# A change to a kernel

A Trainium2 kernel in raw Bass. Each change is traced through the code before it is run; then its result is given, and at the end why.

## The inputs

The reference program's inputs, by name, type and shape:

~~~text
x: float32 [64, 64, 1024]
itok_B_3_7: int32 [64]
itok_B_4_50: int32 [64]
L0_cond_A: float32 [8, 1024, 16]
L0_cond_B: float32 [8, 16, 1024]
L0_ffn_W_base: float32 [1024, 1024]
L0_ffn_b_base: float32 [1024]
L0_ffn_lora_A: float32 [16, 8, 1024]
L0_ffn_lora_B: float32 [16, 1024, 8]
L0_ffn_router_W: float32 [16, 1024]
L0_ffn_router_b: float32 [16]
L0_ffn_domain_prior: float32 [16]
L0_ffn_active: int32 [4]
L1_cond_A: float32 [64, 1024, 16]
L1_cond_B: float32 [64, 16, 1024]
L1_ffn_W: float32 [1024, 1024]
L1_ffn_b: float32 [1024]
L1_ffn_A: float32 [4, 8, 1024]
L1_ffn_Bm: float32 [4, 1024, 8]
L1_ffn_Wr: float32 [4, 1024]
~~~

## The kernel

This version passes the check below. Parts that the changes do not touch are left out, as marked.

~~~python
from contextlib import ExitStack
import concourse.bass as bass
from concourse import mybir
F32 = mybir.dt.float32
F32R = mybir.dt.float32r
BF16 = mybir.dt.bfloat16
I32 = mybir.dt.int32
ALU = mybir.AluOpType
ACT = mybir.ActivationFunctionType
AX = mybir.AxisListType
P = 128
D = 1024
KT = D // P
SEQS = 64
LEN = 64
RANK = 16
GROUP = 8
STEPS = SEQS // GROUP
TOK = GROUP * LEN
HALF = TOK // 2
HSEQ = GROUP // 2
HR_ = HSEQ * RANK
ADAPT0 = 8
EXP = 4
ER = 8
LR = EXP * ER
FC = EXP * (ER + 1)
# ... lines 28 to 30 left out
TT = TOK // P
SLOT = KT * RANK
PACK = KT * (2 * ER + 1) + 2
SLOTS = 2 * CH
WIDE = D + FC
WIDE_PARTS = ((slice(0, 384), 0), (slice(768, WIDE), 1), (slice(384, 768), 2))
F_PART = 1
F_AT = D - 768
QUARTERS = (2, 3, 0, 1)
# ... lines 40 to 47 stand in the diff
        def sb(name, shape, dt=F32):
            return ctx.enter_context(nc.sbuf_tensor(name, shape, dt))
        def split(name, shape):
            return sb(name + "_hi", shape, F32R), sb(name + "_lo", shape, F32R)
        def sem(name):
            return ctx.enter_context(nc.semaphore(name))
# ... lines 54 to 58 left out
        x_second = tuple(nc.alloc_sbuf_tensor_at(f"x_second_{n}", [P, KT, HALF], F32R,
                                                 offset=xraw1_at + i * KT * HALF * 4)
# ... lines 61 to 69 left out
        w1s_at = nc.sbuf_base
        w1s = (w1s_hi, sb("w1s_lo", [P, KT, WIDE], F32R))
        a0_plain = nc.alloc_sbuf_tensor_at("a0_plain", [P, KT, ADAPT0 * RANK], F32, offset=a1s_at)
        w0_plain = nc.alloc_sbuf_tensor_at("w0_plain", [P, KT, WIDE], F32, offset=w1s_hi_at)
# ... lines 74 to 109 stand in the diff
        a0raw = a0_plain[:].rearrange("p k n -> p (k n)")
# ... lines 111 to 117 stand in the diff
        exp1_raw = cm[:, 0:KT * FC].rearrange("p (k c) -> p k c", c=FC)
        ps_p, ps_s, ps_z, ps_h, ps_t = (bank(n) for n in ("ps_p", "ps_s", "ps_z", "ps_h", "ps_t"))
        ps_d = [bank(f"ps_d{i}") for i in range(3)]
        ids_in, ident_in, marks_in, exp0_in, exp1_sem, rows_in, a0_in = (
            sem(n) for n in ("ids_in", "ident_in", "marks_in", "exp0_in", "exp1_in", "rows_in", "a0_in"))
        w0_in = [sem(f"w0_in{i}") for i in range(KT)]
        w1_in = [sem(f"w1_in{i}") for i in range(KT)]
        x_in_sem = [sem(f"x_in{i}") for i in range(CH)]
        x0_in = [sem(f"x0_in{i}") for i in range(CH)]
        gathered = sem("gathered")
        first_gathered = [sem(f"first_gathered{i}") for i in range(2)]
        stored = [sem(f"stored{i}") for i in range(CH)]
        init_done = sem("init_done")
        small_hi, small_lo, rows_hi, rows_lo, w1_hi, w1_lo = (
# ... lines 132 to 145 stand in the diff
        z_sum, q_done, qm_done, c1_done, c1_hi, c1_lo = (
            sem(n) for n in ("z_sum", "q_done", "qm_done", "c1_done", "c1_hi", "c1_lo"))
        d_done, d_out = sem("d_done"), sem("d_out")
# ... lines 149 to 165 left out
        def after_step(eng, signal, count):
            if not (isinstance(count, int) and count == 0):
                eng.wait_ge(signal, count)
        @block.sync
        def _(sp):
# ... lines 171 to 179 left out
            def gather(picks, seqs, signal=gathered):
                for b in seqs:
                    n0, n1 = picks[b]
                    sp.dma_start(b0raw[:, b, :],
                                 b0_tab[bass.ds(n0, 1)].rearrange("a p n -> p (a n)")).then_inc(signal, 16)
                    sp.dma_start(abraw[:, b, :, :].rearrange("p a n -> p (a n)"),
                                 ab1_tab[bass.ds(n1, 1)].rearrange("a p n -> p (a n)")).then_inc(signal, 16)
# ... lines 187 to 225 left out
            for i in range(CH - 1):
                sp.wait_ge(stored[i], 16 * STEPS)
            sp.wait_ge(stored[CH - 1], 16 * (STEPS - 1 + KC))
        @block.tensor
        def _(pe):
            def product(acc, left, right, first=True, final=True):
                (lh, ll), (rh, rl) = left, right
                pe.matmul(acc, lh, rh, start=first, stop=False, skip_group_check=True)
                pe.matmul(acc, lh, rl, start=False, stop=False, skip_group_check=True)
                return pe.matmul(acc, ll, rh, start=False, stop=final, skip_group_check=True)
            def stacked(acc, high, low, right, first=True, final=True):
                n = right.shape[-1]
                pe.matmul(acc, high, right.rearrange("p a n -> p (a n)"), start=first, stop=False,
                          skip_group_check=True)
                return pe.matmul(acc[:, 0:n], low, right[:, 0, :], start=False, stop=final,
                                 skip_group_check=True)
            def part(pair, *index):
                return tuple(t[index] for t in pair)
            ALL = slice(None)
            def wide_product(n, adapters, weights, k):
                cols, at = WIDE_PARTS[n]
                return product(ps_d[at][:, 0:cols.stop - cols.start], part(adapters, ALL, k, ALL),
                               part(weights, ALL, k, cols), k == 0, k == KT - 1)
            def project(g, half):
                first = isinstance(g, int) and g == 0
# ... lines 251 to 254 left out
                for kc in range(CH):
# ... lines 256 to 261 left out
                    for k in range(KC * kc, KC * (kc + 1)):
                        cols = tuple(t[:, k, 2 - 2 * half:4 - 2 * half, :].rearrange("p a n -> p (a n)")
                                     for t in bst)
                        mm = product(ps_p[:, half * HALF:(half + 1) * HALF], cols, part(source, ALL, k, ALL),
                                     k == 0, k == KT - 1)
# ... lines 267 to 273 stand in the diff
            stay_busy(9)
            pe.wait_ge(a0_in, 16)
            for k in range(KT):
# ... lines 277 to 279 left out
            pe.wait_ge(exp0_in, 16 * EXP)
            for k in range(KT):
                mm = plain(ps_d[2][:, 0:FC], a0_plain[:, k, :], exp0_zl[:, :, k, :], k)
            mm.then_inc(m0_done, 1)
            stay_busy(7)
            def turn_m0():
                for banks, m0 in (((ps_s, ps_t), m0s[0]), ((ps_z, ps_h), m0s[1])):
                    for k in range(KT):
                        mm = pe.transpose(banks[k // 4][:, (k % 4) * P:(k % 4 + 1) * P],
                                          m0[:, k * P:(k + 1) * P].bitcast(F32), ident[:])
                    mm.then_inc(m0t_done, 1)
# ... lines 291 to 296 stand in the diff
            pe.wait_ge(small_lo, 3)
            def body(g, par, last):
                after_step(pe, h_sum, 2 * g)
                for k in range(KT):
                    high, low = (t[:, k, 1:3, :].rearrange("p a n -> p (a n)") for t in bst)
                    mm = stacked(ps_h[:, 0:2 * HC], high, low, hr[:, k, :, :],
# ... lines 303 to 413 stand in the diff
            def copy(dst, src):
                return act.activation(dst, src, ACT.Copy)
            def split_x(g, par, half, chunks=range(CH)):
                n = 2 * g + half
                for i in chunks:
                    act.wait_ge(x_in_sem[i], 16 * g)
                    act.wait_ge(x_used, CH * n + (i + 1 - CH))
                    copy(xs[0][:, KC * i:KC * (i + 1), :],
                         xraw[par][:, KC * i:KC * (i + 1), half * HALF:(half + 1) * HALF]).then_inc(x_hi, 1)
            def split_b(g, quarters=QUARTERS):
                if not (isinstance(g, int) and g == 0):
                    act.wait_ge(gathered, 16 * 2 * GROUP * g)
                for q in quarters:
                    copy(b_quarter(bst[0], q), b_raw(q)).then_inc(b_hi, 1)
            def split_a(g):
# ... lines 429 to 442 stand in the diff
            act.wait_ge(bias_step, 1)
            act.activation(cb[:, 1, :], cb[:, 0, :], ACT.Ln).then_inc(ln_done, 1)
            act.wait_ge(ln_done, 1)
            act.activation(ex[:, 0, :], cb[:, 1, :], ACT.Exp)
            act.wait_ge(exp1_sem, 32)
            copy(exp1_hi, exp1_raw).then_inc(small_hi, 1)
# ... lines 449 to 456 stand in the diff
                    for n in range(2):
                        copy(m0s[0][:, n * TOK:(n + 1) * TOK], ps_d[n][:]).then_inc(m0_hi, 1)
                    copy(f0s[:, 0, :], ps_d[2][:, 0:FC]).then_inc(m0_hi, 1)
                act.wait_ge(x0_in[i], 16)
# ... lines 461 to 466 stand in the diff
            split_a(0)
            for k in range(KT):
                act.wait_ge(w1_in[k], 16)
                copy(w1s[0][:, k, 0:D], w1raw[k]).then_inc(w1_hi, 1)
                if k == 1:
                    for n, (dst, banks) in enumerate(((hr_hi, (ps_s, ps_t)), (hr_lo, (ps_z, ps_h)))):
                        act.wait_ge(m0t_done, n + 1)
                        for h in range(2):
                            copy(dst[:, 4 * h:4 * h + 4, 0:P], banks[h][:].rearrange("p (k n) -> p k n", n=P)
# ... lines 476 to 486 stand in the diff
                    cols, at = WIDE_PARTS[n]
                    width = min(cols.stop, D) - cols.start
                    act.wait_ge(m1_done, 3 * g + n + 1)
# ... lines 490 to 515 stand in the diff
                if not last:
                    split_x(g + 1, 1 - par, 0, range(CH) if first else [2, 3])
                wide_high(2)
                if first:
                    split_b(g + 1, QUARTERS[2:4])
                if not last:
                    split_x(g + 1, 1 - par, 1, [0])
                act.wait_ge(c1_done, 2 * g + 1)
                for half in range(2):
# ... lines 525 to 539 stand in the diff
            def low(dst, whole, high):
# ... lines 541 to 553 stand in the diff
                for half in range(2):
# ... lines 555 to 566 stand in the diff
                    dve.wait_ge(b_hi, 4 * g + n + 1)
                    low(b_quarter(bst[1], q), b_raw(q), b_quarter(bst[0], q)).then_inc(b_lo, 1)
            def split_second_x(g, par, chunks):
                for i in chunks:
# ... lines 571 to 580 stand in the diff
                hr_hi[:, :, P:P + LR].rearrange("p k (e r) -> p e k r", e=EXP)).then_inc(small_lo, 1)
            dve.wait_ge(ln_done, 1)
            dve.tensor_tensor(cb[:, 0, :], cb[:, 1, :], exp0_routerb, ALU.add).then_inc(bias_step, 1)
            dve.wait_ge(small_hi, 3)
# ... lines 585 to 597 stand in the diff
                        cols = slice(n * TOK, (n + 1) * TOK)
                        dve.wait_ge(m0_hi, n + 1)
# ... lines 600 to 608 stand in the diff
                        xraw[0][:, KC * i:KC * (i + 1), half * HALF:(half + 1) * HALF],
                        dst[0][:, KC * i:KC * (i + 1), :]).then_inc(x_first_lo, 1)
            split_b(0)
            dve.wait_ge(a_hi, 1)
            low(a1s[1][:].rearrange("p k (b r) -> p b k r", b=GROUP), a_raw,
                a1s[0][:].rearrange("p k (b r) -> p b k r", b=GROUP)).then_inc(a_lo, 1)
            for k in range(KT):
# ... lines 616 to 634 stand in the diff
                    cols, at = WIDE_PARTS[n]
                    width = min(cols.stop, D) - cols.start
# ... lines 637 to 652 stand in the diff
                    dve.tensor_reduce(zs, ps_z[:, 0:TT * 2 * FC].rearrange("p (j a e c) -> p j e c a", j=TT,
                                                                           a=2, e=EXP),
                                      AX.X, ALU.add).then_inc(z_sum, 1)
                    dve.wait_ge(z_sum, 2 * g + layer + 1)
                    logits = zs[:, :, :, ER]
                    if layer == 0:
                        dve.tensor_tensor(lg[:], logits, cb[:, 0:1, :].to_broadcast([P, TT, EXP]), ALU.add
# ... lines 660 to 669 stand in the diff
                    dve.wait_ge(exp_done, 2 * g + layer + 1)
                    dve.tensor_reduce(rs[:, 0, :], ex[:], AX.X, ALU.add).then_inc(sm_step, 1)
                    dve.wait_ge(sm_step, at + 4)
                    dve.reciprocal(rs[:, 1, :], rs[:, 0, :]).then_inc(sm_step, 1)
                    dve.wait_ge(sm_step, at + 5)
                    dve.scalar_tensor_tensor(out=lg[:], in0=ex[:], scalar=2.0,
                                             in1=rs[:, 1, :].rearrange("p (j a) -> p j a", a=1)
# ... lines 677 to 694 stand in the diff
                if first:
                    split_b(g + 1, (0, 1))
# ... lines 697 to 711 stand in the diff
                if not last:
                    split_second_x(g + 1, 1 - par, [0, 1, 2])
                if last:
                    wide_low(2)
                softmax(1)
                if not last:
                    wide_low(2)
# ... lines 719 to 734 stand in the diff
            def low(dst, whole, high):
                return pool.tensor_tensor(dst, whole, high.bitcast(F32), ALU.subtract)
# ... lines 737 to 746 left out
            pool.dma_start(ident[:], identity).then_inc(ident_in, 16)
            pool.wait_ge(ids_in, 16)
            experts = nc.values_load_multi_w_load_instructions(
                ids[0:1, bass.ds(2 * SEQS, EXP)], (mybir.EngineType.Pool,), min_val=0, max_val=15)[1]
            for e, n in enumerate(experts):
                pool.dma_start(exp0_raw[:, e, :], exp0[bass.ds(n, 1)].rearrange("a p n -> p (a n)")
# ... lines 753 to 765 stand in the diff
            def body(g, par, last):
                if not last:
# ... lines 768 to 770 left out
def kernel(x, itok_B_3_7, itok_B_4_50, L0_cond_A, L0_cond_B, L0_ffn_W_base, L0_ffn_b_base, L0_ffn_lora_A,
# ... lines 772 to 784 left out
    rows = np.arange(P)
    seq_of_row, seq_of_col = rows % HR_ // RANK, np.arange(HALF) // LEN
    marks = np.concatenate([
        seq_of_row[:, None] == seq_of_col[None, :],
        np.where(rows[:, None] % RANK == rows[None, :] % RANK, rows[None, :] // RANK, -2),
    ], axis=1).astype(mybir.dt.np(BF16))
# ... lines 791 to 825 left out
~~~

## The check

Each version is built for the chip and then run in the instruction-level simulator with its race detector on. The run must end, and the outputs must be finite and agree with the reference within bounds. A version can fail by a data race, a semaphore race, a deadlock, NaN or inf, wrong values, a read of memory that it has not written, or a refusal by the build. The simulator fills memory that was never written with NaN and refuses most reads of bytes that still belong to an earlier tile.

## Change 1, to the kernel above

~~~diff
--- before.py
+++ after.py
@@ -40,8 +40,7 @@
 EPS = 1e-12
 L1ROWS = (slice(0, HR_), slice(HR_, P))
 L0ROWS = (slice(HR_, P), slice(0, HR_))
-E0ROWS = (slice(HR_, HR_ + LR), slice(0, LR))
-E1ROWS = (slice(HR_ + LR, P), slice(LR, 2 * LR))
+ELO = slice(2 * LR, 3 * LR)
 def two_layer_adapter_lora(nc, x_in, id0_row, all_ids, a0, b0_tab, ab1_tab, w0, w1, exp0, exp0_rows,
                            exp1_in, exp1_rows, bias, identity, marks, out):
     with ExitStack() as ctx:
@@ -74,36 +73,42 @@
         w1_plain = nc.alloc_sbuf_tensor_at("w1_plain", [P, KT, WIDE], F32, offset=w1s_at)
         m0s = split("m0s", [P, D])
         hr = sb("hr", [P, KT, 2, HC], F32R)
-        m1x_hi = sb("m1x_hi", [P, 2, D], F32R)
-        m1x_lo_at = nc.sbuf_base
-        m1x = (m1x_hi, sb("m1x_lo", [P, 2, D], F32R))
-        rows_plain = nc.alloc_sbuf_tensor_at("rows_plain", [P, D], F32, offset=m1x_lo_at)
-        k1 = split("k1", [P, TOK])
-        k2 = split("k2", [P, TOK])
-        c0s = split("c0s", [P, TOK])
+        res_at = nc.sbuf_base
+        res = sb("res", [P, 2, 2, D], F32R)
+        rows_plain = nc.alloc_sbuf_tensor_at("rows_plain", [P, D], F32, offset=res_at)
+        erows = sb("erows", [P, D], F32R)
+        cf_at = nc.sbuf_base
+        cf = sb("cf", [P, 2, TOK], F32R)
+        exp0_plain = nc.alloc_sbuf_tensor_at("exp0_plain", [P, EXP * PACK], F32, offset=cf_at)
+        ce_hi = sb("ce_hi", [P, TOK], F32R)
+        ce_lo = sb("ce_lo", [P, TOK], F32R)
+        cm_at = nc.sbuf_base
         cm = sb("cm", [P, TOK])
-        sel = sb("sel", [P, 2, P], F32R)
+        idi, idf, bia = (nc.alloc_sbuf_tensor_at(n, [P, 2, STEPS], dt, offset=cm_at + (KT * FC + 16 * i) * 4)
+                         for i, (n, dt) in enumerate((("idi", I32), ("idf", F32), ("bia", F32))))
+        pick_at = nc.sbuf_base
+        pick = sb("pick", [P, P], F32R)
+        sel = nc.alloc_sbuf_tensor_at("sel", [P, P], F32, offset=pick_at)
         hsb = sb("hsb", [P, 2, P])
         hb = hsb[:, 1, LR:LR + 1]
-        hts = tuple(t[:, 0:P] for t in c0s)
-        hls = split("hls", [P, 2, P])
+        ht = sb("ht", [P, 2, P], F32R)
+        htx = sb("htx", [P, 2, 2, P], F32R)
+        he = sb("he", [P, P], F32R)
         f0s = sb("f0s", [P, 2, FC], F32R)
+        f0x = sb("f0x", [P, 2, 2, FC], F32R)
         f1s = sb("f1s", [P, 2, 2, FC], F32R)
-        lp = sb("lp", [P, TT * P + HR_])
+        lp = sb("lp", [P, (TT + 1) * HR_])
         lg = sb("lg", [P, TT, EXP])
-        mx = sb("mx", [P, TT])
-        ex = sb("ex", [P, TT, EXP])
         rs = sb("rs", [P, 2, TT])
+        mx, ex = rs[:, 0, :], lg
         ident = sb("ident", [P, P])
-        mark = sb("mark", [P, HALF + P], BF16)
-        mask = mark[:, 0:HALF].rearrange("p (a t) -> p a t", a=1).to_broadcast([P, 2, HALF])
-        adapter_of = mark[:, HALF:]
-        idi = sb("idi", [P, 2, STEPS], I32)
-        idf = sb("idf", [P, 2, STEPS])
+        mark = nc.alloc_sbuf_tensor_at("mark", [P, HALF], BF16, offset=cm_at + (KT * FC + 48) * 4)
+        same_seq = sb("same_seq", [P, HSEQ], BF16)
+        mask = same_seq[:].rearrange("p (b t) -> p b t", t=1).to_broadcast([P, HSEQ, LEN])
+        adapter_of = sb("adapter_of", [P, P], BF16)[:]
         ids = sb("ids", [1, 2 * SEQS + EXP], I32)
-        cb = sb("cb", [P, 2, EXP])
-        bia = sb("bia", [P, 2, KT])
-        bsum = sb("bsum", [P, KT])
+        own_id, bsum = lp[:, TT * HR_:TT * HR_ + STEPS], lp[:, TT * HR_ + STEPS:TT * HR_ + STEPS + KT]
+        cb = lp[:, TT * HR_ + 16:TT * HR_ + 16 + 2 * EXP].rearrange("p (a e) -> p a e", a=2)
         hr_hi, hr_lo = hr[:, :, 0, :], hr[:, :, 1, :]
         exp1_hi, exp1_lo = (w[:, :, D:WIDE] for w in w1s)
         zs = hsb[:].rearrange("p a n -> p (a n)")[:, 0:TT * FC].rearrange("p (j e c) -> p j e c", j=TT, e=EXP)
@@ -111,7 +116,7 @@
         w0raw = [w0_plain[:, k, 0:D] for k in range(KT)]
         rows_raw = rows_plain[:]
         w1raw = [w1_plain[:, k, 0:D] for k in range(KT)]
-        exp0_raw = lp[:, 0:EXP * PACK].rearrange("p (e n) -> p e n", e=EXP)
+        exp0_raw = exp0_plain[:].rearrange("p (e n) -> p e n", e=EXP)
         exp0_zl = exp0_raw[:, :, 0:KT * (ER + 1)].rearrange("p e (k c) -> p e k c", k=KT)
         exp0_cols = exp0_raw[:, :, KT * (ER + 1):PACK - 2].rearrange("p e (k r) -> p e k r", k=KT)
         exp0_routerb, exp0_prior = exp0_raw[:, :, PACK - 2], exp0_raw[:, :, PACK - 1]
@@ -132,14 +137,17 @@
             sem(n) for n in ("small_hi", "small_lo", "rows_hi", "rows_lo", "w1_hi", "w1_lo"))
         m0_done, m0_hi, m0_lo, m0t_done, m0t_copied = (
             sem(n) for n in ("m0_done", "m0_hi", "m0_lo", "m0t_done", "m0t_copied"))
+        sel_turned, pick_ready, f0_picked, f0x_ready, m0_picked, m0x_ready, htx_done, htx_ready = (
+            sem(n) for n in ("sel_turned", "pick_ready", "f0_picked", "f0x_ready", "m0_picked", "m0x_ready",
+                             "htx_done", "htx_ready"))
         x_first_lo = sem("x_first_lo")
         bias_step, ln_done = sem("bias_step"), sem("ln_done")
         x_hi, x_lo, x_lo_dve, x_used = (sem(n) for n in ("x_hi", "x_lo", "x_lo_dve", "x_used"))
         b_hi, b_lo, a_hi, a_lo = (sem(n) for n in ("b_hi", "b_lo", "a_hi", "a_lo"))
-        cm_done, c0_hi, c0_lo, sel_built, sel_done = (
-            sem(n) for n in ("cm_done", "c0_hi", "c0_lo", "sel_built", "sel_done"))
-        k1_hi, k1_lo, h_done, h_sum, h_copied, ht_done, ht_hi, ht_lo = (
-            sem(n) for n in ("k1_hi", "k1_lo", "h_done", "h_sum", "h_copied", "ht_done", "ht_hi", "ht_lo"))
+        cm_done, c0_hi, c0_lo, sel_built = (
+            sem(n) for n in ("cm_done", "c0_hi", "c0_lo", "sel_built"))
+        h_done, h_sum, ht_done, ht_hi, ht_lo = (
+            sem(n) for n in ("h_done", "h_sum", "ht_done", "ht_hi", "ht_lo"))
         m1_done, m1_hi, m1_lo, f1_lo = (sem(n) for n in ("m1_done", "m1_hi", "m1_lo", "f1_lo"))
         z_done, sm_step, exp_done, alpha_done, l_done, t_done, l_hi, l_lo = (
             sem(n) for n in ("z_done", "sm_step", "exp_done", "alpha_done", "l_done", "t_done", "l_hi", "l_lo"))
@@ -267,7 +275,7 @@
                     mm.then_inc(x_used, 1)
             def stay_busy(count):
                 for _ in range(count):
-                    pe.matmul(ps_z[:], k2[0][:, 0:P], k2[1][:], start=True, stop=True, skip_group_check=True)
+                    pe.matmul(ps_z[:], ce_hi[:, 0:P], ce_hi[:], start=True, stop=True, skip_group_check=True)
             def plain(acc, left, right, k):
                 return pe.matmul(acc, left, right, start=k == 0, stop=k == KT - 1, skip_group_check=True)
             pe.wait_ge(init_done, 1)
@@ -291,6 +299,22 @@
             pe.wait_ge(ident_in, 16)
             pe.wait_ge(m0_lo, 2)
             turn_m0()
+            def turn_sel(g, to):
+                pe.wait_ge(sel_built, g + 1)
+                pe.transpose(to, sel[:], ident[:]).then_inc(sel_turned, 1)
+            def pick_f0(g, to):
+                pe.wait_ge(pick_ready, g + 1)
+                pe.matmul(to, pick[:], f0s[:].rearrange("p a n -> p (a n)"), start=True, stop=True,
+                          skip_group_check=True).then_inc(f0_picked, 1)
+            def pick_m0(chunk, to):
+                cols = slice(chunk * HALF, (chunk + 1) * HALF)
+                for n in range(2):
+                    mm = pe.matmul(to[:, n * HALF:(n + 1) * HALF], pick[:], m0s[n][:, cols], start=True,
+                                   stop=True, skip_group_check=True)
+                mm.then_inc(m0_picked, 1)
+            pe.wait_ge(m0_lo, 3)
+            turn_sel(0, ps_d[0][:, 0:P])
+            pick_f0(0, ps_d[1][:, 0:2 * FC])
             project(0, 0)
             project(0, 1)
             pe.wait_ge(m0t_copied, 4)
@@ -303,111 +327,131 @@
                                  k == 0, k == KT - 1)
                 mm.then_inc(h_done, 1)
                 first = isinstance(g, int) and g == 0
-                def selected():
-                    pe.wait_ge(sel_built, 2 * g + 2)
-                    pe.wait_ge(c0_lo, g + 1)
-                    after_step(pe, c1_done, 2 * g)
-                    for half in range(2):
-                        cols = slice(half * HALF, (half + 1) * HALF)
-                        pe.matmul(ps_s[:, cols], sel[:, half, :], c0s[0][:, cols], start=True, stop=False,
-                                  skip_group_check=True)
-                        mm = pe.matmul(ps_s[:, cols], sel[:, half, :], c0s[1][:, cols], start=False, stop=True,
-                                       skip_group_check=True)
-                    mm.then_inc(sel_done, 1)
                 def wide(n, chunks=range(KT)):
                     for k in chunks:
                         mm = wide_product(n, a1s, w1s, k)
                     if k == KT - 1:
                         mm.then_inc(m1_done, 1)
-                def route(layer, coefs, weights):
+                def route(layer, weights):
                     for j in range(TT):
                         if layer == 1 and j % 2 == 0:
                             pe.wait_ge(c1_lo, 2 * g + j // 2 + 1)
-                        high, low = part(coefs, ALL, slice(j * P, (j + 1) * P))
-                        mm = stacked(ps_z[:, j * 2 * FC:(j + 1) * 2 * FC], high, low,
-                                     weights[:, j // 2, :, :] if layer else weights[:])
+                        high, low = (cf[:, n, j * P:(j + 1) * P] for n in range(2))
+                        mm = stacked(ps_z[:, j * 2 * FC:(j + 1) * 2 * FC], high, low, weights[:, j // 2, :, :])
                     mm.then_inc(z_done, 1)
                 def turn():
                     for j in range(TT):
-                        at = j * P + (j // 2) * HR_
-                        mm = pe.transpose(ps_t[:, j * P:(j + 1) * P], lp[:, at:at + P], ident[:])
+                        mm = pe.transpose(ps_t[:, j * P:(j + 1) * P], lp[:, j * HR_:j * HR_ + P], ident[:])
                     mm.then_inc(t_done, 1)
                 pe.wait_ge(a_lo, g + 1)
                 if first:
-                    pe.wait_ge(m0_lo, 3)
+                    pe.wait_ge(f0x_ready, 2)
                     for k in range(KT):
                         pe.wait_ge(w1_lo, k + 1)
                         for n in range(2):
                             mm = wide_product(n, a1s, w1s, k)
                             if k == KT - 1:
                                 mm.then_inc(m1_done, 1)
-                        if k == KT - 2:
-                            selected()
+                        if k in (3, 4):
+                            pick_m0(k - 3, (ps_s, ps_z)[k - 3])
                 else:
-                    selected()
                     after_step(pe, d_out, KT * g)
                     wide(0)
-                pe.wait_ge(h_copied, g + 1)
-                after_step(pe, l_lo, 4 * g)
+                pe.wait_ge(h_sum, 2 * g + 2)
+                if first:
+                    pe.wait_ge(m0x_ready, 4)
+                else:
+                    pe.wait_ge(m0x_ready, 8 * g + 8)
                 pe.transpose(ps_t[:, 0:P], hsb[:, 0, :], ident[:])
                 pe.transpose(ps_t[:, P:2 * P], hsb[:, 1, :], ident[:]).then_inc(ht_done, 1)
-                pe.wait_ge(k1_lo, g + 1)
+                pe.wait_ge(c0_lo, g + 1)
+                pe.wait_ge(f0x_ready, 2 * g + 2)
                 after_step(pe, l_done, 2 * g)
-                route(0, k1, f0s)
+                route(0, f0x)
                 if not first:
                     wide(1)
                 wide(2, range(KT // 2))
+                pe.wait_ge(ht_lo, g + 1)
+                for n in range(2):
+                    mm = pe.matmul(ps_h[:, n * P:(n + 1) * P], pick[:], ht[:, n, :], start=True, stop=True,
+                                   skip_group_check=True)
+                mm.then_inc(htx_done, 1)
                 pe.wait_ge(l_done, 2 * g + 1)
-                pe.wait_ge(ht_lo, g + 1)
                 turn()
-                wide(2, range(KT // 2, KT))
-                product(ps_s[:], part(hts, ALL, ALL), part(k1, ALL, ALL), True, False)
-                pe.wait_ge(l_lo, 4 * g + 2)
-                for half in range(2):
-                    cols = slice(half * HALF, (half + 1) * HALF)
-                    mm = product(ps_s[:, cols], part(hls, ALL, half, ALL), part(k2, ALL, cols), False, True)
-                mm.then_inc(q_done, 1)
+                wide(2, range(KT // 2, 3 * KT // 4 if last else KT))
+                def query():
+                    pe.wait_ge(htx_ready, 2 * g + 2)
+                    for half in range(2):
+                        cols = slice(half * HALF, (half + 1) * HALF)
+                        product(ps_s[:, cols], (htx[:, half, 0, :], htx[:, half, 1, :]),
+                                (cf[:, 0, cols], cf[:, 1, cols]), half == 0, False)
+                    pe.wait_ge(l_lo, 2 * g + 1)
+                    pe.wait_ge(l_hi, 4 * g + 2)
+                    pe.matmul(ps_s[:], he[:], ce_hi[:], start=False, stop=False, skip_group_check=True)
+                    pe.matmul(ps_s[:], he[:], ce_lo[:], start=False, stop=True,
+                              skip_group_check=True).then_inc(q_done, 1)
+                query()
+                if last:
+                    wide(2, range(3 * KT // 4, KT))
+                if first:
+                    pick_m0(2, ps_h)
                 banks = result_banks(last)
-                def from_layer0(m):
-                    product(banks[m % len(banks)][:], part(m0s, ALL, slice(m * P, (m + 1) * P)), part(k1, ALL, ALL),
-                            True, False)
+                def from_layers(m):
+                    for half in range(2):
+                        cols = slice(half * HALF, (half + 1) * HALF)
+                        product(banks[m % len(banks)][:, cols],
+                                (res[:, half, 0, m * P:(m + 1) * P], res[:, half, 1, m * P:(m + 1) * P]),
+                                (cf[:, 0, cols], cf[:, 1, cols]), half == 0, False)
                 def start_results(tiles):
                     for m in tiles:
-                        if m < 3:
-                            pe.wait_ge(m1_lo, 6 * g + (4, 4, 6)[m])
-                        from_layer0(m)
-                if last:
-                    start_results((0, 1, 3))
-                else:
+                        pe.wait_ge(m1_lo, 6 * g + (4, 4, 6, 6, 6)[m])
+                        from_layers(m)
+                if not last:
                     project(g + 1, 0)
                 pe.wait_ge(f1_lo, 2 * g + 2)
-                route(1, k2, f1s)
+                route(1, f1s)
+                if first:
+                    pick_m0(3, ps_s)
                 if last:
-                    start_results((4, 2))
+                    start_results((0, 1, 2, 3, 4))
                 else:
                     project(g + 1, 1)
-                if last:
-                    from_layer0(5)
                 pe.wait_ge(l_done, 2 * g + 2)
                 turn()
                 if last:
-                    from_layer0(6)
+                    from_layers(5)
+                    from_layers(6)
                 else:
+                    if first:
+                        pe.wait_ge(m0x_ready, 8)
                     start_results(range(3))
-                pe.wait_ge(l_lo, 4 * g + 4)
+                pe.wait_ge(l_lo, 2 * g + 2)
+                pe.wait_ge(l_hi, 4 * g + 4)
                 for m in range(KT):
-                    if m >= len(banks):
-                        if not last:
-                            pe.wait_ge(d_out, KT * g + (m + 1 - len(banks)))
-                            from_layer0(m)
-                    for half in range(2):
-                        cols = slice(half * HALF, (half + 1) * HALF)
-                        mm = product(banks[m % len(banks)][:, cols], part(m1x, ALL, half, slice(m * P, (m + 1) * P)),
-                                     part(k2, ALL, cols), False, True)
-                    mm.then_inc(d_done, 1)
+                    if m >= len(banks) and not last:
+                        pe.wait_ge(d_out, KT * g + (m + 1 - len(banks)))
+                        from_layers(m)
+                    acc = banks[m % len(banks)]
+                    pe.matmul(acc[:], erows[:, m * P:(m + 1) * P], ce_hi[:], start=False, stop=False,
+                              skip_group_check=True)
+                    pe.matmul(acc[:], erows[:, m * P:(m + 1) * P], ce_lo[:], start=False, stop=True,
+                              skip_group_check=True).then_inc(d_done, 1)
                     if last and m == 3:
                         pe.wait_ge(d_out, KT * g + 1)
-                        from_layer0(KT - 1)
+                        from_layers(KT - 1)
+                    if not last:
+                        if m == 0:
+                            turn_sel(g + 1, ps_h[:, 0:P])
+                        if m == 2:
+                            pick_f0(g + 1, ps_h[:, P:P + 2 * FC])
+                            pick_m0(0, ps_s)
+                        if m == 4:
+                            pick_m0(1, ps_z)
+                        if m == 6:
+                            pe.wait_ge(cm_done, g + 2)
+                            pick_m0(2, ps_p)
+                        if m == 7:
+                            pick_m0(3, ps_t)
             steps(pe, body)
         @block.scalar
         def _(act):
@@ -429,14 +473,24 @@
                 if not (isinstance(g, int) and g == 0):
                     act.wait_ge(gathered, 16 * 2 * GROUP * g)
                 copy(a1s[0][:].rearrange("p k (b r) -> p b k r", b=GROUP), a_raw).then_inc(a_hi, 1)
-            def h_and_k1(g):
-                act.wait_ge(h_sum, 2 * g + 2)
-                copy(hsb[:, 1, HR_:HR_ + LR], hsb[:, 1, 0:LR]).then_inc(h_copied, 1)
-                act.wait_ge(sel_done, g + 1)
-                copy(k1[0][:], ps_s[:]).then_inc(k1_hi, 1)
             def c0_high(g):
                 act.wait_ge(cm_done, g + 1)
-                copy(c0s[0][:], cm[:]).then_inc(c0_hi, 1)
+                after_step(act, d_done, KT * g)
+                copy(cf[:, 0, :], cm[:]).then_inc(c0_hi, 1)
+            def pick_high(g, src):
+                act.wait_ge(sel_turned, g + 1)
+                copy(pick[:], src).then_inc(pick_ready, 1)
+            def f0x_high(g, src):
+                act.wait_ge(f0_picked, g + 1)
+                for half in range(2):
+                    copy(f0x[L0ROWS[half], half, :, :].rearrange("p a n -> p (a n)"), src[L0ROWS[half], :]
+                         ).then_inc(f0x_ready, 1)
+            def m0x_high(g, chunk, src):
+                act.wait_ge(m0_picked, 4 * g + chunk + 1)
+                for half in range(2):
+                    rows = L0ROWS[half]
+                    copy(res[rows, half, :, chunk * HALF:(chunk + 1) * HALF],
+                         src[rows, :].rearrange("p (a n) -> p a n", a=2)).then_inc(m0x_ready, 1)
             act.wait_ge(exp0_in, 16 * EXP)
             copy(hr_hi[:, :, P:P + LR].rearrange("p k (e r) -> p e k r", e=EXP), exp0_cols
                  ).then_inc(small_hi, 1)
@@ -449,8 +503,7 @@
             copy(hr_hi[:, :, P + LR:P + LR + 1], bia[:, 0, :].rearrange("p (k a) -> p k a", a=1)
                  ).then_inc(small_hi, 1)
             act.wait_ge(rows_in, 16 * (EXP + 1))
-            for half in range(2):
-                copy(m1x[0][L0ROWS[half], half, :], rows_raw[L0ROWS[0], :]).then_inc(rows_hi, 1)
+            copy(erows[0:HR_, :], rows_raw[0:HR_, :]).then_inc(rows_hi, 1)
             for i in range(CH):
                 if i == CH - 1:
                     act.wait_ge(m0_done, 1)
@@ -461,6 +514,8 @@
                 for half, dst in enumerate((xs, x_second)):
                     copy(dst[0][:, KC * i:KC * (i + 1), :],
                          xraw[0][:, KC * i:KC * (i + 1), half * HALF:(half + 1) * HALF]).then_inc(x_hi, 1)
+            pick_high(0, ps_d[0][:, 0:P])
+            f0x_high(0, ps_d[1][:, 0:2 * FC])
             for i in range(2):
                 act.wait_ge(first_gathered[i], 16 * GROUP)
                 split_b(0, QUARTERS[2 * i:2 * i + 2])
@@ -476,11 +531,10 @@
                                  ).then_inc(m0t_copied, 1)
                 if k == 4:
                     c0_high(0)
-            h_and_k1(0)
+            for chunk in range(2):
+                m0x_high(0, chunk, (ps_s, ps_z)[chunk])
             def body(g, par, last):
                 first = isinstance(g, int) and g == 0
-                if not first:
-                    h_and_k1(g)
                 if not last and not first:
                     split_b(g + 1)
                 def wide_high(n):
@@ -490,26 +544,28 @@
                     for half in range(2):
                         if n == F_PART:
                             copy(f1s[L1ROWS[half], half, 0, :], ps_d[at][L1ROWS[half], F_AT:F_AT + FC])
-                        copy(m1x[0][L1ROWS[half], half, cols.start:cols.start + width],
+                        copy(res[L1ROWS[half], half, 0, cols.start:cols.start + width],
                              ps_d[at][L1ROWS[half], 0:width]).then_inc(m1_hi, 1)
                 def coef_high(layer):
                     act.wait_ge(t_done, 2 * g + layer + 1)
-                    for half in range(2):
-                        rows, cols = (E0ROWS, E1ROWS)[layer][half], slice(half * HALF, (half + 1) * HALF)
-                        copy(k2[0][rows, cols], ps_t[rows, cols]).then_inc(l_hi, 1)
+                    copy(ce_hi[0:HR_, :], ps_t[0:HR_, :]).then_inc(l_hi, 1)
+                    act.wait_ge(l_hi, 4 * g + 2 * layer + 1)
+                    copy(ce_hi[HR_:P, :], ce_hi[0:HR_, :].bitcast(F32)).then_inc(l_hi, 1)
                 def softmax_exp(layer):
                     act.wait_ge(sm_step, 9 * g + 4 * layer + 3)
                     act.activation(ex[:], lg[:], ACT.Exp).then_inc(exp_done, 1)
                 wide_high(0)
                 act.wait_ge(ht_done, g + 1)
-                copy(hts[0][:], ps_t[:, 0:P]).then_inc(ht_hi, 1)
-                for half in range(2):
-                    rows = E0ROWS[half]
-                    copy(hls[0][rows, half, :], ps_t[rows, P:2 * P]).then_inc(ht_hi, 1)
+                copy(ht[:, 0, :], ps_t[:, 0:P]).then_inc(ht_hi, 1)
+                copy(he[0:LR, :], ps_t[0:LR, P:2 * P]).then_inc(ht_hi, 1)
                 if not last and not first:
                     split_x(g + 1, 1 - par, 0, [0, 1])
                 softmax_exp(0)
                 wide_high(1)
+                act.wait_ge(htx_done, g + 1)
+                for half in range(2):
+                    copy(htx[L0ROWS[half], half, :, :].rearrange("p a n -> p (a n)"), ps_h[L0ROWS[half], 0:2 * P]
+                         ).then_inc(htx_ready, 1)
                 coef_high(0)
                 if first:
                     split_b(g + 1, QUARTERS[0:2])
@@ -525,15 +581,24 @@
                     cols = slice(half * HALF, (half + 1) * HALF)
                     if half == 1:
                         act.wait_ge(c1_done, 2 * g + 2)
-                    copy(k2[0][L1ROWS[half], cols], cm[L1ROWS[half], cols]).then_inc(c1_hi, 1)
+                    copy(cf[L1ROWS[half], 0, cols], cm[L1ROWS[half], cols]).then_inc(c1_hi, 1)
+                if first:
+                    m0x_high(0, 2, ps_h)
                 if not last:
                     split_x(g + 1, 1 - par, 1, range(1, CH))
                 softmax_exp(1)
+                if first:
+                    m0x_high(0, 3, ps_s)
                 if not last:
                     split_a(g + 1)
                 coef_high(1)
                 if not last:
+                    pick_high(g + 1, ps_h[:, 0:P])
+                    f0x_high(g + 1, ps_h[:, P:P + 2 * FC])
+                    for chunk, src in enumerate((ps_s, ps_z, ps_p)):
+                        m0x_high(g + 1, chunk, src)
                     c0_high(g + 1)
+                    m0x_high(g + 1, 3, ps_t)
             steps(act, body)
         @block.vector
         def _(dve):
@@ -541,13 +606,15 @@
                 return dve.tensor_tensor(dst, whole, high.bitcast(F32), ALU.subtract)
             def masked(g):
                 dve.wait_ge(x_used, 2 * CH * (g + 1))
-                dve.tensor_tensor(cm[:].rearrange("p (a t) -> p a t", a=2),
-                                  ps_p[:].rearrange("p (a t) -> p a t", a=2), mask, ALU.mult).then_inc(cm_done, 1)
+                for half in range(2):
+                    cols = slice(half * HALF, (half + 1) * HALF)
+                    ins = dve.tensor_tensor(cm[:, cols].rearrange("p (b t) -> p b t", t=LEN),
+                                            ps_p[:, cols].rearrange("p (b t) -> p b t", t=LEN), mask, ALU.mult)
+                ins.then_inc(cm_done, 1)
             def select(g):
-                after_step(dve, sel_done, g)
-                for half in range(2):
-                    dve.tensor_scalar(sel[:, half, :], adapter_of, idf[:, half, bass.ds(g, 1)], None,
-                                      ALU.is_equal).then_inc(sel_built, 1)
+                after_step(dve, htx_done, g)
+                dve.tensor_scalar(sel[:], adapter_of, own_id[:, bass.ds(g, 1)], None, ALU.is_equal
+                                  ).then_inc(sel_built, 1)
             def h_to_sbuf(g):
                 whole = hsb[:].rearrange("p a n -> p (a n)")
                 dve.wait_ge(h_done, g + 1)
@@ -555,12 +622,9 @@
                     dve.tensor_reduce(whole[L1ROWS[half], 0:HC],
                                       ps_h[L1ROWS[1 - half], 0:2 * HC].rearrange("p (a n) -> p n a", a=2),
                                       AX.X, ALU.add).then_inc(h_sum, 1)
-            def k1_low(g):
-                dve.wait_ge(k1_hi, g + 1)
-                low(k1[1][:], ps_s[:], k1[0][:]).then_inc(k1_lo, 1)
             def c0_low(g):
                 dve.wait_ge(c0_hi, g + 1)
-                low(c0s[1][:], cm[:], c0s[0][:]).then_inc(c0_lo, 1)
+                low(cf[:, 1, :], cm[:], cf[:, 0, :]).then_inc(c0_lo, 1)
             def split_b(g, order=range(4)):
                 for n in order:
                     q = QUARTERS[n]
@@ -571,10 +635,12 @@
                     dve.wait_ge(x_hi, 2 * CH * g + CH + i + 1)
                     low(xs[1][:, KC * i:KC * (i + 1), :], xraw[par][:, KC * i:KC * (i + 1), HALF:],
                         xs[0][:, KC * i:KC * (i + 1), :]).then_inc(x_lo_dve, 1)
-            for t in (*hls, f1s, *k2):
+            for t in (ce_hi, ce_lo, he, f0x, f1s, htx):
                 dve.memset(t[:].bitcast(F32), 0.0)
+            dve.memset(lp[:], 0.0)
             dve.memset(hr[:, :, :, HC - 1:HC].bitcast(F32), 0.0)
             dve.memset(hsb[:, 1, :], 0.0).then_inc(init_done, 1)
+            dve.wait_ge(init_done, 1)
             dve.wait_ge(small_hi, 1)
             dve.tensor_scalar(cb[:, 0, :], exp0_prior, EPS, None, ALU.add).then_inc(bias_step, 1)
             low(hr_lo[:, :, P:P + LR].rearrange("p k (e r) -> p e k r", e=EXP), exp0_cols,
@@ -585,13 +651,18 @@
             low(exp1_lo, exp1_raw, exp1_hi).then_inc(small_lo, 1)
             low(hr_lo[:, :, P + LR:P + LR + 1], bia[:, 0, :].rearrange("p (k a) -> p k a", a=1),
                 hr_hi[:, :, P + LR:P + LR + 1]).then_inc(small_lo, 1)
-            dve.tensor_tensor(bsum[:], bia[:, 0, :], bia[:, 1, :], ALU.add).then_inc(bias_step, 1)
-            dve.wait_ge(marks_in, 32)
+            dve.tensor_tensor(bsum, bia[:, 0, :], bia[:, 1, :], ALU.add).then_inc(bias_step, 1)
+            dve.wait_ge(marks_in, 48)
             dve.tensor_copy(idf[:], idi[:]).then_inc(bias_step, 1)
-            for i, half in enumerate((1, 0)):
-                dve.wait_ge(rows_hi, i + 1)
-                low(m1x[1][L0ROWS[half], half, :], rows_raw[L0ROWS[0], :], m1x[0][L0ROWS[0], 0, :]
-                    ).then_inc(rows_lo, 1)
+            dve.wait_ge(bias_step, 4)
+            dve.tensor_tensor(own_id, idf[:, 0, :], idf[:, 1, :], ALU.add).then_inc(bias_step, 1)
+            dve.wait_ge(bias_step, 5)
+            dve.tensor_scalar(own_id, own_id, 1.0, None, ALU.add).then_inc(bias_step, 1)
+            dve.tensor_copy(same_seq[:], mark[:, 0:HALF:LEN]).then_inc(bias_step, 1)
+            dve.wait_ge(rows_hi, 1)
+            low(erows[HR_:P, :], rows_raw[0:HR_, :], erows[0:HR_, :]).then_inc(rows_lo, 1)
+            dve.wait_ge(bias_step, 6)
+            select(0)
             for i in range(CH):
                 if i == CH - 1:
                     for n in range(2):
@@ -600,9 +671,6 @@
                         low(m0s[1][:, cols], ps_d[n][:], m0s[0][:, cols]).then_inc(m0_lo, 1)
                     dve.wait_ge(m0_hi, 3)
                     low(f0s[:, 1, :], ps_d[2][:, 0:FC], f0s[:, 0, :]).then_inc(m0_lo, 1)
-                    dve.wait_ge(small_lo, 3)
-                    dve.wait_ge(bias_step, 4)
-                    dve.memset(lp[:], 0.0).then_inc(init_done, 1)
                 for half, dst in enumerate((xs, x_second)):
                     dve.wait_ge(x_hi, 2 * i + half + 1)
                     low(dst[1][:, KC * i:KC * (i + 1), :],
@@ -616,19 +684,18 @@
                 dve.wait_ge(w1_hi, k + 1)
                 low(w1s[1][:, k, 0:D], w1raw[k], w1s[0][:, k, 0:D]).then_inc(w1_lo, 1)
                 if k == 3:
+                    dve.wait_ge(small_lo, 3)
+                    dve.wait_ge(bias_step, 7)
                     masked(0)
-                    select(0)
                 if k == 4:
                     h_to_sbuf(0)
                 if k == 5:
                     c0_low(0)
-            dve.wait_ge(init_done, 2)
-            k1_low(0)
             def body(g, par, last):
                 first = isinstance(g, int) and g == 0
                 if not first:
+                    c0_low(g)
                     h_to_sbuf(g)
-                    k1_low(g)
                 if not last and not first:
                     split_b(g + 1)
                 def wide_low(n):
@@ -637,16 +704,14 @@
                     to = slice(cols.start, cols.start + width)
                     for half in range(2):
                         dve.wait_ge(m1_hi, 6 * g + 2 * n + half + 1)
-                        low(m1x[1][L1ROWS[half], half, to], ps_d[at][L1ROWS[half], 0:width],
-                            m1x[0][L1ROWS[half], half, to]).then_inc(m1_lo, 1)
                         if n == F_PART:
                             low(f1s[L1ROWS[half], half, 1, :], ps_d[at][L1ROWS[half], F_AT:F_AT + FC],
                                 f1s[L1ROWS[half], half, 0, :]).then_inc(f1_lo, 1)
+                        low(res[L1ROWS[half], half, 1, to], ps_d[at][L1ROWS[half], 0:width],
+                            res[L1ROWS[half], half, 0, to]).then_inc(m1_lo, 1)
                 def coef_low(layer):
-                    for half in range(2):
-                        rows, cols = (E0ROWS, E1ROWS)[layer][half], slice(half * HALF, (half + 1) * HALF)
-                        dve.wait_ge(l_hi, 4 * g + 2 * layer + half + 1)
-                        low(k2[1][rows, cols], ps_t[rows, cols], k2[0][rows, cols]).then_inc(l_lo, 1)
+                    dve.wait_ge(l_hi, 4 * g + 2 * layer + 1)
+                    low(ce_lo[0:HR_, :], ps_t[0:HR_, :], ce_hi[0:HR_, :]).then_inc(l_lo, 1)
                 def softmax(layer):
                     at = 9 * g + (4 if layer else 0)
                     dve.wait_ge(z_done, 2 * g + layer + 1)
@@ -660,10 +725,10 @@
                                           ).then_inc(sm_step, 1)
                         dve.wait_ge(sm_step, at + 1)
                         logits = lg[:]
-                    dve.tensor_reduce(mx[:], logits, AX.X, ALU.max).then_inc(sm_step, 1)
+                    dve.tensor_reduce(mx, logits, AX.X, ALU.max).then_inc(sm_step, 1)
                     dve.wait_ge(sm_step, at + 2)
                     dve.tensor_tensor(lg[:], logits,
-                                      mx[:].rearrange("p (j a) -> p j a", a=1).to_broadcast([P, TT, EXP]),
+                                      mx.rearrange("p (j a) -> p j a", a=1).to_broadcast([P, TT, EXP]),
                                       ALU.subtract).then_inc(sm_step, 1)
                     if layer == 1 and not last:
                         split_second_x(g + 1, 1 - par, [3])
@@ -677,18 +742,15 @@
                                              .to_broadcast([P, TT, EXP]),
                                              op0=ALU.mult, op1=ALU.mult).then_inc(alpha_done, 1)
                     dve.wait_ge(alpha_done, 2 * g + layer + 1)
-                    to = lp[:, HR_:HR_ + TT * P].rearrange("p (j e r) -> p j e r", j=TT, r=ER)[
+                    to = lp[:, 0:TT * HR_].rearrange("p (j e r) -> p j e r", j=TT, r=ER)[
                         :, :, layer * EXP:(layer + 1) * EXP, :]
                     dve.tensor_tensor(to, zs[:, :, :, 0:ER],
                                       lg[:].rearrange("p j (e a) -> p j e a", a=1)
                                       .to_broadcast([P, TT, EXP, ER]), ALU.mult).then_inc(l_done, 1)
                 wide_low(0)
-                dve.wait_ge(ht_hi, 3 * g + 3)
-                low(hts[1][:], ps_t[:, 0:P], hts[0][:])
-                for half in range(2):
-                    rows = E0ROWS[half]
-                    ins = low(hls[1][rows, half, :], ps_t[rows, P:2 * P], hls[0][rows, half, :])
-                ins.then_inc(ht_lo, 1)
+                dve.wait_ge(ht_hi, 2 * g + 2)
+                low(ht[:, 1, :], ps_t[:, 0:P], ht[:, 0, :])
+                low(he[ELO, :], ps_t[0:LR, P:2 * P], he[0:LR, :]).then_inc(ht_lo, 1)
                 softmax(0)
                 wide_low(1)
                 coef_low(0)
@@ -697,15 +759,15 @@
                 dve.wait_ge(q_done, g + 1)
                 for half in range(2):
                     cols = slice(half * HALF, (half + 1) * HALF)
-                    dve.scalar_tensor_tensor(out=ps_s[:, cols], in0=ps_s[:, cols], scalar=hb,
-                                             in1=mark[:, 0:HALF], op0=ALU.add, op1=ALU.mult
+                    query = ps_s[:, cols].rearrange("p (b t) -> p b t", t=LEN)
+                    dve.scalar_tensor_tensor(out=query, in0=query, scalar=hb, in1=mask, op0=ALU.add, op1=ALU.mult
                                              ).then_inc(qm_done, 1)
                     dve.wait_ge(qm_done, 2 * g + half + 1)
                     dve.tensor_tensor(cm[:, cols], cm[:, cols], ps_s[:, cols], ALU.add).then_inc(c1_done, 1)
                 for half in range(2):
                     cols = slice(half * HALF, (half + 1) * HALF)
                     dve.wait_ge(c1_hi, 2 * g + half + 1)
-                    low(k2[1][L1ROWS[half], cols], cm[L1ROWS[half], cols], k2[0][L1ROWS[half], cols]
+                    low(cf[L1ROWS[half], 1, cols], cm[L1ROWS[half], cols], cf[L1ROWS[half], 0, cols]
                         ).then_inc(c1_lo, 1)
                 if first:
                     split_b(g + 1, (2, 3))
@@ -719,16 +781,13 @@
                 coef_low(1)
                 if not last:
                     masked(g + 1)
+                    select(g + 1)
                 banks = result_banks(last)
                 for m in range(KT):
                     dve.wait_ge(d_done, KT * g + m + 1)
                     dve.scalar_tensor_tensor(out=xraw[par][:, m, :], in0=banks[m % len(banks)][:],
                                              scalar=bsum[:, m:m + 1], in1=xraw[par][:, m, :],
                                              op0=ALU.add, op1=ALU.add).then_inc(d_out, 1)
-                    if not last and m == 1:
-                        select(g + 1)
-                    if not last and m == 2:
-                        c0_low(g + 1)
             steps(dve, body)
         @block.gpsimd
         def _(pool):
@@ -753,13 +812,14 @@
                                ).then_inc(exp0_in, 16)
             pool.dma_start(exp1_raw.rearrange("p k c -> p (k c)"), exp1_in).then_inc(exp1_sem, 16)
             pool.dma_start(bia[:], bias).then_inc(exp1_sem, 16)
-            pool.dma_start(mark[:], marks).then_inc(marks_in, 16)
+            pool.dma_start(mark[:], marks[:, 0:HALF]).then_inc(marks_in, 16)
+            pool.dma_start(adapter_of, marks[:, HALF:]).then_inc(marks_in, 16)
             pool.dma_start(idi[:], id0_row).then_inc(marks_in, 16)
             for e, n in enumerate(experts):
-                r0 = E0ROWS[0].start + e * ER
+                r0 = e * ER
                 pool.dma_start(rows_raw[r0:r0 + ER, :],
                                exp0_rows[bass.ds(n, 1)].rearrange("a r o -> (a r) o")).then_inc(rows_in, 16)
-            pool.dma_start(rows_raw[E1ROWS[0], :], exp1_rows).then_inc(rows_in, 16)
+            pool.dma_start(rows_raw[LR:2 * LR, :], exp1_rows).then_inc(rows_in, 16)
             for i in range(CH):
                 pool.dma_start(xraw[0][:, KC * i:KC * (i + 1), :], x_in[0, :, KC * i:KC * (i + 1), :]
                                ).then_inc(x0_in[i], 16)
~~~

### Trace

1. Hunks, in order.
- Constants: E0ROWS/E1ROWS go; `ELO` = rows 64:96 (HR_ = 64, LR = 32).
- Buffers: m1x, k1, k2, c0s, hls go. New: `res`, `erows`, `cf`, `ce_hi`, `ce_lo`, `pick` with `sel` on its bytes, `ht`, `htx`, `he`, `f0x`. `exp0_plain` lies on `cf`, `rows_plain` on `res`; `idi`, `idf`, `bia`, `mark` lie in `cm`; `own_id`, `bsum`, `cb` lie in the tail of `lp`; `mx` is in `rs`, `ex` is `lg`.
- Semaphores: eight new ones; k1_*, sel_done, h_copied go.
- PE: `turn_sel`, `pick_f0`, `pick_m0`, new `query`, `from_layers`, `erows` products. Banks ps_d[0], ps_d[1], ps_s, ps_z, ps_h, ps_p, ps_t gain uses.
- ACT: `pick_high`, `f0x_high`, `m0x_high`, htx copies.
- DVE: `own_id`, `same_seq`, one `select`, `erows` low rows, `res` low.
- Pool: marks split into two DMAs, new row starts.

2. Overlays. KT*FC = 288 words; idi at 288, idf at 304, bia at 320, mark at 336, and its 512 bytes end at word 464 of 512. `exp0_plain` is 4*138 = 552 words within cf's 1024. The lp tail starts at 256: own_id 256:264, bsum 264:272, cb 272:280, within 320. All fit.

3. Does `masked(0)` overwrite cm before its guests are read? DVE has passed `small_hi, 3`, so the ACT reads are done, then waits `small_lo, 3` and `bias_step, 7`. The bias_step increments are cb, cb+routerb, bsum, idf, own_id, own_id+1, same_seq: seven. Three marks DMAs give 48, as waited for. `c0_high(0)` writes cf after cm_done 1; PE's reads of exp0 ended before m0_done, which ACT awaited. Closed.

4. lp and cb: DVE zeroes lp, then `dve.wait_ge(init_done, 1)` precedes the first cb write. The last turn, j = 3, reads lp[:, 192:320]; its tail goes to PSUM rows 64:128, and only `ps_t[0:HR_, :]` is copied. The tail is finite and unused.

5. Expert arithmetic: he holds high in 0:32 and low in 64:96; ce_hi is repeated in 64:128, while ce_lo's upper half is zero. `he` with ce_hi gives high·high + low·high, and with ce_lo it gives high·low. Three products, as before. `erows` does the same with 64 rows. Rows 32:64 of he stay zero. Is `own_id = idf0 + idf1 + 1` right? It is if the absent half holds -1; the host lines are left out, and the old equality against each half is consistent with a filler.

6. Startup on PE: `m0_lo, 3` means ACT and DVE have finished reading ps_d[0], ps_d[1]. `select(0)` precedes the x loop on DVE, so sel_built reaches 1; turn_sel raises sel_turned; ACT `pick_high(0)` after its x loop raises pick_ready; pick_f0 follows. ACT's x loop needs m0_done and x0_in only. `f0x_ready, 2` guards the overwrite of ps_d[1]. No cycle.

7. Aliased sel and pick: could select(1) overwrite pick while pick_m0(3) of step 0 reads it? DVE reaches select(1) after `coef_low(1)`, which needs l_hi, which needs t_done 2, raised by a turn issued after pick_m0(3). The Trainium skill states that MATMULs complete in program order. Closed. `pick_high(1)` waits for sel_turned 2.

8. Step 0 counts: m0_picked goes 1, 2 at k = 3, 4; 3 after query; 4 after route(1). m0x_ready is two per chunk: 4 before the h transposes, 8 before `start_results(range(3))`. For g = 1 the wait is 16, and body 0's four picks supply 8 to 16. Counts agree.

9. res reuse: chunk 0 (columns 0:256, tiles 0, 1) is picked after m = 2; chunk 1 after m = 4 (tiles 2, 3); chunk 2 after m = 6; chunk 3 after m = 7. Each pick follows the last reader of its tiles on PE, and ACT waits for the pick. Closed.

10. Banks at a step's end, for g = 0 into 1. ps_s, ps_z, ps_t: ACT reads them in m0x_high(1, 0, 1, 3); PE rewrites ps_t, ps_z and ps_s in body 1 only after `m0x_ready, 8 * g + 8` = 16. ps_p: pick_m0(2) waits cm_done 2; project(2) comes after the 16. These close.

11. ps_h. At m = 0 PE runs `turn_sel(g + 1, ps_h[:, 0:P])`, at m = 2 `pick_f0(g + 1, ps_h[:, P:P + 2 * FC])`, writing columns 128:200. ACT reads them with `f0x_high(g + 1, ps_h[:, P:P + 2 * FC])`, raising f0x_ready to 4. Who holds back the next PE write to ps_h? Body 1 opens with `after_step(pe, h_sum, 2 * g)`, that is h_sum ≥ 2, and then `stacked(ps_h[:, 0:2 * HC], ...)`. HC exceeds P + LR, so columns 128:200 are overwritten. h_sum reached 2 early in step 0, before f0x_high(1) existed. That wait covers only the DVE reduction.

12. Is there an indirect order? After pick_f0, PE waits for: d_out 1 to 5 at m = 3..7 (DVE, which itself waits only on d_done), and cm_done 2 (DVE masked(1), before its d loop, which waits on x_used and x splits). Neither DVE chain waits on an ACT instruction issued after f0x_high(1). `pick_ready, 2` orders pick_high's read, but not f0x_high, issued after it. pick_m0 waits for nothing from ACT. The first PE wait that covers ACT's f0x read is `m0x_ready, 16`, or `f0x_ready, 2 * g + 2` = 4, both after the h products of body 1.

13. Could the hidden `steps` helper order it? Its lines are left out. The counts are cumulative in g, and after_step handles carried dependencies explicitly, so a barrier per step is not indicated. In ordinary timing ACT has five result tiles of slack, but slack is not an order. The Trainium skill says PSUM needs guarding by bank × quadrant, and that TensorE writing against a ScalarE read of one bank collides.

14. Remaining places: htx reads of ps_h precede `htx_ready` in query, and pick_m0(2, ps_h) comes after it. Step 0's ps_h read closes by m0x_ready 8 before turn_sel(1). ex = lg is handed over by sm_step and exp_done. The operands in `low` with two SBUF inputs (rows_raw[0:64], erows[0:64]) start in one quadrant. Nothing else found.

15. Ranking: the only fault met is the PE rewrite of ps_h at the start of body g + 1 against ACT's f0x_high(g + 1) read, unordered on the printed lines. Values would probably still come out right by timing, so the forecast is a report by the race detector; the residual doubt is the hidden step helper.

Verdict before the run: it fails with a data race (chance of passing: 24 in 100).

### Result

The version failed with a data race.

~~~text
PsumBankConflict: PSUM bank conflict (core 0): PE WRITE(ps_h) and the earlier Activation READ(ps_h) both use PSUM bank 3, partitions 0-31, and nothing orders them: the earlier instruction is Activation instruction #82 and engine PE is only synchronized with Activation instructions through #80.
Prior Instruction I-3139 : ACT Activation out=[dt.float32r@f0x_set+72:[[144, 64], [1, 72]]] in=[dt.float32@ps_h_set+128:[[512, 64], [1, 72]], 0, 1, 0] func=ActivationFunctionType.Copy  update:S[f0x_ready]++1
Current Instruction I-2119 :  PE Matmult wait:S[h_sum]>=R[PE_tmp_2116] out=[dt.float32@ps_h_set:[[512, 128], [1, 324]]] in=[dt.float32r@hr_set:[[2592, 128], [1, 324]], dt.float32r@bst_hi_set+64:[[2048, 128], [1, 128]]] start_tensor_calc=True stop_tensor_calc=False tile_size=(128, 128) tile_position=(0, 0) 
~~~

## Trying a fix

Steps 11 and 12 found this. ACT #82 is the half-1 `f0x_high` copy of `ps_h` from column 128; PE, covered through #80, has the 324-column `stacked` write, waiting only on `h_sum`. A repair must make body g's first `ps_h` write wait for `f0x_ready` 2g + 2.

~~~diff
--- before.py
+++ after.py
@@ -322,4 +322,5 @@
             def body(g, par, last):
                 after_step(pe, h_sum, 2 * g)
+                pe.wait_ge(f0x_ready, 2 * g + 2)
                 for k in range(KT):
                     high, low = (t[:, k, 1:3, :].rearrange("p a n -> p (a n)") for t in bst)
~~~

Each `f0x_high` raises `f0x_ready` by two, so 2g + 2 covers both reads, and ACT order covers `pick_high` before them. Those copies need only `sel_turned` and `f0_picked`, both raised before body g's products, so no cycle appears. At step 0 the count 2 is equally reachable. The other bank handovers recount cleanly; the remaining risk is a later race or wrong values hidden by this early stop, including whatever the unseen host layout implies for `own_id`. Chance of passing: 80 in 100.

The patched version failed with a data race.

~~~text
RaceCondition: Single-core race (core 0)
WRITE(bst_hi) without proper synchronization with prior op READ(bst_hi) which is PE instruction #361, but this WRITE is only synchronized with PE instructions through #360.
Prior Instruction I-2123 :  PE Matmult wait:S[f0x_ready]>=R[PE_tmp_2120] out=[dt.float32@ps_h_set:[[512, 128], [1, 324]]] in=[dt.float32r@hr_set:[[2592, 128], [1, 324]], dt.float32r@bst_hi_set+64:[[2048, 128], [1, 128]]] start_tensor_calc=True stop_tensor_calc=False tile_size=(128, 128) tile_position=(0, 0) 
Current Instruction I-3171 : ACT Activation wait:S[gathered]>=R[Activation_tmp_3168] out=[dt.float32r@bst_hi_set+128:[[2048, 128], [16, 4], [256, 8], [1, 16]]] in=[dt.float32@abraw_set:[[2048, 128], [256, 4], [1, 128]], 0, 1, 0] func=ActivationFunctionType.Copy  update:S[b_hi]++1
~~~

### A second try, on top of the first

The first fault is gone: the same `ps_h` product now carries the `f0x_ready` wait, and a race which the early stop hid shows. PE #361 reads `bst_hi` in the h product of body g; ACT's `split_b(g + 1)` overwrites `bst_hi` after waiting only for `gathered`, with PE covered through #360. The change set it off by deleting `h_and_k1(g)`, whose `h_sum` wait for 2g + 2 stood before that split and followed `h_done`. A repair must order ACT's split after all h products of body g. Waiting for `h_done` at g + 1 in the branch does so directly. DVE's split follows `h_to_sbuf(g)`, which has that wait; in body 0 ACT splits B only after `coef_high(0)`, whose `t_done` comes later on PE. Neither place needs mending.

~~~diff
--- before.py
+++ after.py
@@ -538,4 +538,5 @@
                 first = isinstance(g, int) and g == 0
                 if not last and not first:
+                    act.wait_ge(h_done, g + 1)
                     split_b(g + 1)
                 def wide_high(n):
~~~

The last h product raises `h_done` to g + 1, and PE completes matmuls in order, so the wait covers every `bst` read of that body and the earlier projections. Those products need ACT work only from the preceding body, so no cycle forms, and the next increment follows `f0x_ready` from later ACT work. Other waits lost with `h_and_k1` and `selected` have replacements on recount. A further hidden race or wrong host filler remains possible. Chance of passing: 80 in 100.

The patched version passed the check.

The pass confirms both orderings, and each is a cure; the patched version was not run on a chip. The f0x wait before `route` is now redundant. The first try's "must" is too strict: any other order after the f0x copies would also serve. Its "need only" omits that the copies also follow `coef_high(1)` on ACT. The second's "every `bst` read of that body" is false: body g's `project(g + 1, 0)` and `project(g + 1, 1)` read the new split, after it.

## Why change 1 failed

The PSUM page of the Trainium skill gives the first rule: a TensorE write that overlaps a ScalarE read of one bank and quadrant raises PSUM_COLLISION, and the reader mostly gets wrong data. A chip would be harmed if the two overlapped. Before the change the `h_sum` wait sufficed on the printed lines, since ACT took no f0x copy from `ps_h`.

The second rule concerns SBUF: engines run unsynchronized, so a write over an operand that another engine reads must be ordered after those reads, by a direct wait or through other waits. The wait for `gathered` shows that new raw data has arrived, not that PE has finished with the old split.

The trace in hindsight. The forecast was right, and steps 11 and 12 decided it.

Step 12 is false in "The first PE wait that covers ACT's f0x read is `m0x_ready, 16`": `h_sum` ≥ 4 comes just before it, and DVE's `c0_low(1)`, waiting on `c0_hi` 2, precedes that reduction. It still follows the h products.

Step 13 rested on the left-out `steps`; the result settles that it gave no order.

Step 1 lists the `h_copied` and `k1_*` semaphores as gone, but the trace never asks what the waits in `h_and_k1(g)` had protected. So steps 14 and 15 found nothing beyond the `ps_h` fault, and the race on `bst_hi` came to light only in the run of the first try.

To carry over. When a change gives a PSUM bank a new reader on another engine, check that the next writer is ordered after that reader too, directly or through other waits, and not just after the old one; when a block is deleted, list the later writes that its waits also protected.
